# A change to a kernel

A Trainium2 kernel in raw Bass. Each change is traced through the code before it is run; then its result is given, and at the end why.

## The inputs

From the reference program:

~~~python
kernel_name = 'mk_decoder_preln_d1_seqx_r8_1b7959'
~~~

The reference program's inputs, by name, type and shape:

~~~text
x: float32 [128, 64, 128]
ctx_1024: float32 [128, 64, 128]
L0_attn_wq: float32 [128, 128]
L0_attn_bq: float32 [128]
L0_attn_wk: float32 [128, 128]
L0_attn_bk: float32 [128]
L0_attn_wv: float32 [128, 128]
L0_attn_bv: float32 [128]
L0_attn_wo: float32 [128, 128]
L0_attn_bo: float32 [128]
L0_xattn_Wq: float32 [128, 128]
L0_xattn_bq: float32 [128]
L0_xattn_Wk: float32 [128, 128]
L0_xattn_bk: float32 [128]
L0_xattn_Wv: float32 [128, 128]
L0_xattn_bv: float32 [128]
L0_xattn_Wo: float32 [128, 128]
L0_xattn_bo: float32 [128]
L0_ffn_norm_scale: float32 [128]
L0_ffn_w_router: float32 [8, 128]
L0_ffn_w_up: float32 [8, 512, 128]
L0_ffn_w_down: float32 [8, 128, 256]
~~~

## The kernel

This version passes the check below. Parts that the changes do not touch are left out, as marked.

~~~python
from contextlib import ExitStack
import math
import concourse.bass as bass
from concourse import mybir
F32, BF16 = mybir.dt.float32, mybir.dt.bfloat16
I32, U32 = mybir.dt.int32, mybir.dt.uint32
ALU = mybir.AluOpType
ACT = mybir.ActivationFunctionType
AX = mybir.AxisListType
P = 128
B, L, E, H = 128, 64, 128, 16
D = E // H
T = B * L
NT = T // P
GT = 4
NG = NT // GT
GW = GT * P
NE, HID, TOPK = 8, 256, 2
LAGS = 5
NPAIR = NE * (NE - 1) // 2
NPW = 32
NXI = NPAIR
XS = NXI // 2
UNROLL = 8
NX = 8
AHEAD = 5
PACK = 4
W_E = 2 * HID + 2 * E
ROW = E + 7
DEST, EXPERT, GATE, SLOPE, MEAN = E, E + 1, E + 3, E + 5, E + 6
NTAB = 4
BATCHES = [(0, 4), (4, 4), (8, 3), (11, 3), (14, 2)]
CHOICE = [7, 11, 14, 16, 18]
PAIRED = [8, 12, 15, 17, 18]
COUNTED = [9, 13, 16, 18, 18]
RANKED = [10, 14, 17, 19, 19]
STORED = [11, 12, 13]
LOADED = [4, 5, 6, 7, 8, 9, 10, 11]
NB = len(BATCHES)
MAXB = max(ng for _, ng in BATCHES) * GT
SEL_SCORED, SEL_GAP, SEL_PICKED = 6, 9, 15
NSORT = 16
PRE, EARLY_V = 5, 2
LN_EPS, ATT_EPS, RMS_EPS = 1e-5, 1e-6, 1e-6
DIAG_PARTS = [(0, 8), (8, 14)]
EARLY_B = 2 * GT * DIAG_PARTS[-1][1]
OCT = P // (B - EARLY_B)
PITCH = L * (2 * L + 1)
HALF = E // 2
def need(eng, sem, count):
    if not (isinstance(count, int) and count <= 0):
        eng.wait_ge(sem, count)
def bcast_rows(ap, rows, first, width):
    return bass.AP(ap.tensor, first, [[0, rows], [1, width]])
def build(nc, x, ctx_t, ctx_r, wqkv_p, b_all, wo, wq2, wk2, wv2t, wo2, bq2, bk2, bv2, scale, w_router, w_experts,
          tri, stri, ident, iota, dest, walk, place, late_in, out):
    with ExitStack() as ctx:
        def sb(name, shape, dt=F32):
            return ctx.enter_context(nc.sbuf_tensor(name, shape, dt))
        def sem(name):
            return ctx.enter_context(nc.semaphore(name))
        def sems(name, n):
            return [sem(f"{name}{i}") for i in range(n)]
        gram_d = nc.dram_tensor("gram_d", (B * L * 2 * L,), F32).ap()
        gram_t = nc.dram_tensor("gram_t", ((B - EARLY_B) * PITCH,), F32).ap()
        prob_d = nc.dram_tensor("prob_d", (B * 2 * L,), F32).ap()
        xs_d = nc.dram_tensor("xs_d", (T, ROW), F32).ap()
# ... lines 68 to 93 left out
        NBIAS = 2 * E
# ... lines 95 to 100 left out
        X = sb("X", [P, NT, E])
        st_a, mv_a = sb("st_a", [P, GT, 6]), [sb(f"mv_a{i}", [P, GT, 2]) for i in range(2)]
        ve_a, rs_a = sb("ve_a", [P, GT]), [sb(f"rs_a{i}", [P, GT]) for i in range(2)]
        mr_a, nb_a = sb("mr_a", [P, GT]), [sb(f"nb_a{i}", [P, GT]) for i in range(2)]
        xh = sb("xh", [P, GT, E])
# ... lines 106 to 113 left out
        R = sb("R", [P, (D + 1) * E])
# ... lines 115 to 117 left out
        on = sb("on", [P, GT, E])
        oT = sb("oT", [P, GW])
        st_c, mv_c = sb("st_c", [P, GT, 6]), [sb(f"mv_c{i}", [P, GT, 2]) for i in range(2)]
        ve_c, rs_c = sb("ve_c", [P, GT]), [sb(f"rs_c{i}", [P, GT]) for i in range(2)]
        mr_c, nb_c = sb("mr_c", [P, GT]), [sb(f"nb_c{i}", [P, GT]) for i in range(2)]
        xh2 = sb("xh2", [P, GT, E])
        last_mr = sb("last_mr", [P, GT // 2])
        x2T, k2T = sb("x2T", [P, GW]), sb("k2T", [P, GW])
        ct = [sb(f"ct{i}", [P, GW]) for i in range(2)]
        gd = [sb(f"gd{i}", [P, GT, 2, L]) for i in range(2)]
        mean, mean_early, mean_late = (sb(n, [P, L]) for n in ("mean", "mean_early", "mean_late"))
        top8 = sb("top8", [P, 8])
        keep, away, scores = sb("keep", [P, L]), sb("away", [P, L]), sb("scores", [P, L])
# ... lines 131 to 141 left out
        def u_of(g):
            return u_early[g] if g < PRE - 2 else u[g % 2]
# ... lines 144 to 169 left out
            def __init__(self, p):
                def tile(at, width):
                    first_col = (p * (7 * NE + 2 * NPAIR) + at) * MAXB
                    return shared[:, first_col:first_col + width * MAXB].rearrange("p (m w) -> p m w", m=MAXB)
                self.equal, self.cand, self.masked = (tile(i * NE, NE) for i in range(3))
                self.chosen = [tile((3 + i) * NE, NE) for i in range(TOPK)]
                self.either = tile(5 * NE, 2 * NE).rearrange("p m (c e) -> p m c e", c=2)
                self.pos, self.mine = tile(7 * NE, NPAIR), tile(7 * NE + NPAIR, NPAIR)
        selection = [Selection(p) for p in range(2)]
        pair_row = shared[:, 0:NT * NPAIR].rearrange("p (t c) -> p t c", c=NPAIR)
        PAIRS = NSORT // 2
        def halves(ap, *dims):
            names = " ".join("abcd"[:len(dims)])
            return ap.bitcast(BF16).rearrange(f"p ({names}) -> p {names}", **dict(zip("abcd", dims)))
        is_low = [halves(shared[:, i * PAIRS * P:(i + 1) * PAIRS * P], PAIRS, P, 2) for i in range(2)]
        SORT = 2 * PAIRS * P
# ... lines 186 to 191 left out
        LATE = NX * (ROW + E)
# ... lines 193 to 201 left out
        def psum(name, banks=1):
            return ctx.enter_context(nc.psum_tensor(name, [P, banks * 512], F32))
# ... lines 204 to 212 left out
        x_in = sems("x_in", 2)
        ct_in = sems("ct_in", 2)
        a_st, a_mv, a_ve, a_rs, a_xh = sem("a_st"), sem("a_mv"), sem("a_ve"), sem("a_rs"), sem("a_xh")
        a_ex = sem("a_ex")
        a_mr, a_nb, c_mr, c_nb = sem("a_mr"), sem("a_nb"), sem("c_mr"), sem("c_nb")
# ... lines 218 to 220 left out
        c_den, c_rden, c_on, c_tr, c_oT, c_y, c_x1, c_st, c_mv, c_ve, c_rs = (
            sem(n) for n in ("c_den", "c_rden", "c_on", "c_tr", "c_oT", "c_y", "c_x1", "c_st", "c_mv", "c_ve", "c_rs"))
        d_xh, d_tr, d_xT, d_k, d_kT, d_gram, d_gd = (
            sem(n) for n in ("d_xh", "d_tr", "d_xT", "d_k", "d_kT", "d_gram", "d_gd"))
        w_mean, w_ch, kk_ch, kk_mm, kk_w = (sem(n) for n in ("w_mean", "w_ch", "kk_ch", "kk_mm", "kk_w"))
        gram_out = sems("gram_out", 2)
        last_nb = sem("last_nb")
        diag_in, mean_ch, mean_mm, prob_e = sem("diag_in"), sem("mean_ch"), sem("mean_mm"), sem("prob_e")
        prob_out, circ_0, circ_in = sem("prob_out"), sem("circ_0"), sems("circ_in", 2)
        fold_wide, fold_mm, fold_w, fold_ch = (sem(n) for n in ("fold_wide", "fold_mm", "fold_w", "fold_ch"))
        e_v, e_u, e_y, e_x2, e_st, e_mv, e_ve, e_rs = (
            sem(n) for n in ("e_v", "e_u", "e_y", "e_x2", "e_st", "e_mv", "e_ve", "e_rs"))
        e_root, e_nb, e_vr, e_ms = sem("e_root"), sem("e_nb"), sem("e_vr"), sem("e_ms")
# ... lines 234 to 250 left out
        b_vo = vo3[:].unsqueeze(1).broadcast_to([P, GT, E])
        def settle(eng):
            eng.sem_inc(settled, 1)
        def grp(n, i=None):
            if i is None:
                return n, n % 2, n // 2
            return 2 * i + n, n % 2, i + n // 2
        FIRST, LAST = -2, NG + 1
        def slots(eng, slot):
            for n in range(FIRST, 4):
                slot(n, None)
            with eng.Fori(2, (NG - 2) // 2) as i:
                slot(0, i)
                slot(1, i)
            for n in range(NG - 2, LAST + 1):
                slot(n, None)
        def stage(n, i, shift):
            if i is None and not 0 <= n + shift < NG:
                return None
            return grp(n + shift, i)
        def pairs(eng, count, body):
            body(0)
            with eng.Fori(1, count) as i:
                body(i)
        def cross_slots(slot):
            for n in range(-1, NG + 4):
                slot(n)
        def cross_stage(n, shift):
            return grp(n + shift) if 0 <= n + shift < NG else None
        def batches_at(slots, n):
            return [(b, GT * g, GT * ng) for b, (g, ng) in enumerate(BATCHES) if slots[b] == n]
        def expert_stage(n, i, shift):
            j, m = n + shift, NXI + n + shift
            if i is None:
                return (j, m - XS, m % NX, m // NX) if -XS <= j < NT else None
            return UNROLL * i + j, UNROLL * i + m - XS, m % NX, UNROLL // NX * i + m // NX
        def items_of(i, j):
            return (1,) if i is None and j == -XS else (0, 1)
        def new_pair(j):
            return [((2 * (j + XS) + h) % NX, (2 * (j + XS) + h) // NX) for h in range(2)]
        def expert_of(load, packs, n, i, shift, h):
            at = n if i is None else UNROLL * i + n
            if n < 0:
                c, k = 0, n + shift
            else:
                c, k = n % UNROLL // PACK, n % PACK
            if k == 0 and h == 0:
                packs[c] = load(pack_i[0:1, dyn(at + shift + 1, 1)], min_val=0, max_val=(NE * NE) ** PACK - 1)
            return (packs[c] >> (6 * k + 3 * h)) & (NE - 1)
        def expert_slots(eng, slot):
            for n in range(-XS - 2, UNROLL):
                slot(n, None)
            with eng.Fori(1, NT // UNROLL - 1) as i:
                for n in range(UNROLL):
                    slot(n, i)
            for n in range(NT - UNROLL, NT + 1):
                slot(n, None)
# ... lines 308 to 310 left out
        def _(sp):
            def x_load(i):
                for k in range(2):
                    need(sp, x_in[k], i * 16)
                    sp.dma_start(X[:, bass.ds((2 * i + k) * GT, GT), :],
                                 x[:, bass.ds((2 * i + k) * GT, GT), :]).then_inc(x_in[k], 16)
            x_load(0)
            n_w = 0
            for dst, src in ((wqkv[:], wqkv_p), (id_s[:], ident), (b_wide, bcast_rows(b_all, P, 0, 3 * E)),
                             (bias_f, bcast_rows(b_all, 3, 3 * E, NBIAS))):
                sp.dma_start(dst, src).then_inc(const_in, 16)
            for dst, src in ((wo_s[:], wo), (wq2_s[:], wq2), (wk2_s[:], wk2), (wv2t_s[:], wv2t),
                             (wo2_s[:], wo2), (bq2_s[:], bq2), (bk2_s[:], bk2), (bv2_s[:], bv2), (scale_s[:], scale),
                             (wr_s[:], w_router), (tris_s[:], tri), (stri_s[:], stri),
                             (iota_s[:], iota), (dest_s[:], dest), (walk_s[:], walk), (place_s[:], place),
                             (late_of, late_in)):
                sp.dma_start(dst, src).then_inc(w_in, 16)
                n_w += 16
            assert n_w == N_W
# ... lines 330 to 333 left out
            def gram_store(g, p, r):
                sp.wait_ge(d_gd, g + 1)
                settle(sp)
                need(sp, gram_out[p], 16 * r)
                sp.dma_start(bass.AP(gram_d.tensor, g * (GT * P * 2 * L), [[2 * L, P], [P * 2 * L, GT], [1, 2 * L]]),
                             gd[p][:].rearrange("p t a b -> p t (a b)")).then_inc(gram_out[p], 16)
            def gram_and_context(i):
                for k in range(2):
                    g, p, r = grp(k, i)
                    gram_store(g, p, r)
                    sp.wait_ge(d_k, g + 1)
                    sp.dma_start(ct[p][:], ctx_t[:, bass.ds((g + 2) * GW, GW)]).then_inc(ct_in[p], 16)
            def diagonals(first, last):
                for k in range(2):
                    sp.wait_ge(gram_out[k], 16 * last // 2)
                a, n = first * 2 * GT, (last - first) * 2 * GT
                sp.dma_start(diag[a:a + n], bass.AP(gram_d.tensor, a * L * 2 * L, [[L * 2 * L, n], [2 * L + 1, L], [1, L]])
                             ).then_inc(diag_in, 16)
# ... lines 352 to 357 left out
            def ctx_load(g, p, r):
                sp.dma_start(ct[p][:], ctx_r[:, dyn(g * GW, GW)]).then_inc(ct_in[p], 16)
# ... lines 360 to 376 left out
            def circ_load(g, p, r):
                for h in range(2 if g >= 2 else 1):
                    src = bass.AP(prob_d.tensor, g * (GT * 2 * 2 * L) + (h * 2 * L + 1), [[1, L], [2 * 2 * L, GT], [1, L]])
                    sp.dma_start(circ[p][h * L:(h + 1) * L, :, h * L:(h + 1) * L], src).then_inc(circ_in[p], 16)
# ... lines 381 to 387 left out
            def row_store(g):
                b = next(b for b, (gb, ng) in enumerate(BATCHES) if gb <= g < gb + ng)
                t = GT * g
                sp.wait_ge(f_xr, t + GT)
                sp.wait_ge(e_ms, 2 * b + 2)
                sp.wait_ge(s_gate, 2 * b + 3)
                sp.dma_start(bass.AP(xs_d.tensor, t * P * ROW, [[ROW, P], [P * ROW, GT], [1, ROW]]),
                             xs[:, t:t + GT, :]).then_inc(xs_out, 16)
# ... lines 396 to 409 left out
        def _(pool):
# ... lines 411 to 420 left out
            pool.wait_ge(setup, 3)
            def variance(g, p, stats, seen, ve, ve_sem, rs, rs_sem, normed):
                need(pool, rs_sem, g)
                pool.wait_ge(seen, GT * g + GT)
                settle(pool)
                nc.gpsimd.tensor_scalar(ve[:], stats[p][:, :, 1], 1.0, LN_EPS, ALU.mult, ALU.add).then_inc(ve_sem, 1)
            def root(g, p, stats, seen, ve, ve_sem, rs, rs_sem, normed):
                pool.wait_ge(ve_sem, g + 1)
                need(pool, normed, GT * (g - 1))
                nc.gpsimd.tensor_tensor(rs[p][:], ve[:], power[:], ALU.pow).then_inc(rs_sem, 1)
            def features(g, p, r, k):
                t = GT * g + k
                pool.wait_ge(a_ex, t + 1)
                need(pool, b_mul, t - 2 * GT + 1)
                need(pool, b_dots, 2 * (g - 1) - 1)
                need(pool, a_outer, t - 2 * GT + 1)
                nc.gpsimd.tensor_tensor(qk[p][:, k, :], ex[k % 2][:], rl[k % 2][:], ALU.add).then_inc(a_f, 1)
            def outer_product(g, p, r, k):
                t = GT * g + k
                pool.wait_ge(a_f, t + 1)
                pool.wait_ge(a_pev, 3 * t + 3)
                need(pool, b_run, t - GT + 1)
                kk = qk[p][:, k, E:2 * E].rearrange("p (h d) -> p h d", h=H)
                vv = v8[k % 2][:].rearrange("p (h e) -> p h e", h=H)
                nc.gpsimd.tensor_tensor(
                    outer[k].rearrange("p (h e d) -> p h e d", h=H, e=D), vv.unsqueeze(3).broadcast_to([P, H, D, D]),
                    kk.unsqueeze(2).broadcast_to([P, H, D, D]), ALU.mult).then_inc(a_outer, 1)
            def slot(n, i):
                a0, a1, c = stage(n, i, 2), stage(n, i, 1), stage(n, i, -1)
                of_a = a0 and (a0[0], a0[1], mv_a, a_mv, ve_a, a_ve, rs_a, a_rs, a_xh)
                of_c = c and (c[0], c[1], mv_c, c_mv, ve_c, c_ve, rs_c, c_rs, d_xh)
                if i is None and n == -1:
                    pool.wait_ge(bias_ch, 8)
                if a1:
                    features(*a1, 0)
                if a0:
                    variance(*of_a)
                if a1:
                    outer_product(*a1, 0)
                    features(*a1, 1)
                if a0:
                    root(*of_a)
                if a1:
                    outer_product(*a1, 1)
                    features(*a1, 2)
                if c:
                    variance(*of_c)
                if a1:
                    outer_product(*a1, 2)
                    features(*a1, 3)
                if c:
                    root(*of_c)
                if a1:
                    outer_product(*a1, 3)
            slots(pool, slot)
            for k in range(2):
                nc.gpsimd.memset(circ[k][:], 0.0).then_inc(circ_0, 1)
            def cross_slot(n):
                e = cross_stage(n, 0)
                if e:
                    g, p, r = e
# ... lines 482 to 487 left out
                    pool.wait_ge(e_ve, 2 * g + 1)
                    nc.gpsimd.tensor_tensor(rs_e[:, 0, own], vv_e[:, 0, own], power2[:, 0], ALU.pow).then_inc(e_root, 1)
                    pool.wait_ge(e_root, g + 1)
                    nc.gpsimd.tensor_tensor(mr_e[:, own], mv_e[:, own, 0], rs_e[:, 0, own], ALU.mult).then_inc(e_mr, 1)
                    pool.wait_ge(e_mr, g + 1)
                    nc.gpsimd.tensor_scalar(nb_e[:, own], mr_e[:, own], -1.0, None, ALU.mult).then_inc(e_nb, 1)
                    pool.wait_ge(e_ve, 2 * g + 2)
                    nc.gpsimd.tensor_tensor(rs_e[:, 1, own], vv_e[:, 1, own], power2[:, 1], ALU.pow).then_inc(e_rs, 1)
            cross_slots(cross_slot)
            def gather(m):
                q = m % NX
                if m >= NXI + NX:
                    pool.wait_ge(yg_out[(m - NXI) % NX], 16 * ((m - NXI) // NX))
                elif m >= NX:
                    pool.wait_ge(x_tr, (m - NX) // 2 + 1)
                    pool.wait_ge(x_eq, 2 * ((m - NX) // 2) + 2)
                rows = row_u[:, NT + m:NT + m + 1] if m < NXI else row_u[:, m - NXI:m - NXI + 1]
                nc.gpsimd.indirect_dma_start(xg[q], None, xs_d[:, :], bass.IndirectOffsetOnAxis(ap=rows, axis=0)
                                             ).then_inc(xg_in[q], 16)
            def write_rows(j):
                q = j % NX
                pool.wait_ge(x_y, XS + j + 1)
                settle(pool)
                nc.gpsimd.indirect_dma_start(
                    out[:, :], bass.IndirectOffsetOnAxis(ap=xg[(NXI + j) % NX][:, DEST:DEST + 1].bitcast(U32), axis=0),
                    yg[q], None).then_inc(yg_out[q], 16)
# ... lines 514 to 527 left out
        def _(act):
            v_halves = bass.AP(bank[1][:].tensor, 0, [[512, P], [HALF + 2 * E, 2], [1, HALF]])
            def a_evac_xT(g, p, r):
                act.wait_ge(a_tr, g + 1)
                need(act, a_proj, GT * g)
                nc.scalar.activation(xT[:], bank[5][:], ACT.Copy).then_inc(a_xT, 1)
            def a_evac_proj(g, p, r, k):
                t = GT * g + k
                act.wait_ge(a_proj, t + 1)
                need(act, a_f, t - 1)
                nc.scalar.activation(ex[k % 2][:], bank[1][:, HALF:HALF + 2 * E], ACT.Relu, scale=-1.0).then_inc(a_pev, 1)
                nc.scalar.activation(rl[k % 2][:], bank[1][:, HALF:HALF + 2 * E], ACT.Relu).then_inc(a_pev, 1)
                need(act, a_outer, t - 1)
                nc.scalar.activation(v8[k % 2][:].rearrange("p (c x) -> p c x", c=2), v_halves, ACT.Copy).then_inc(a_pev, 1)
                act.wait_ge(a_pev, 3 * t + 1)
                nc.scalar.activation(ex[k % 2][:], ex[k % 2][:], ACT.Exp, scale=-1.0).then_inc(a_ex, 1)
            def denominators(g, p, r):
                act.wait_ge(b_dots, 2 * g + 2)
                nc.scalar.activation(den[:], den[:], ACT.Copy, bias=ATT_EPS).then_inc(c_den, 1)
            def negative_mean(g, p, mv, mv_sem, mr, mr_sem):
                act.wait_ge(mv_sem, GT * g + GT)
                nc.scalar.activation(mr[:], mv[p][:, :, 0], ACT.Copy, scale=-1.0).then_inc(mr_sem, 1)
            def norm(g, p, rs, rs_sem, mr, mr_sem, nb, nb_sem, dst, dst_sem, own=GT):
                act.wait_ge(rs_sem, g + 1)
                act.wait_ge(mr_sem, g + 1)
                for k in range(own):
                    nc.scalar.activation(nb[p][:, k:k + 1], mr[:, k:k + 1], ACT.Copy, bias=1.0, scale=rs[p][:, k:k + 1]).then_inc(nb_sem, 1)
                for k in range(own):
                    act.wait_ge(nb_sem, GT * g + k + 1)
                    nc.scalar.activation(dst[:, k, :], X[:, bass.ds(GT * g + k, 1), :].rearrange("p a b -> p (a b)"),
                                         ACT.Identity, bias=nb[p][:, k:k + 1], scale=rs[p][:, k:k + 1]).then_inc(dst_sem, 1)
            def slot(n, i):
                a0, a1, b, c, d = (stage(n, i, s) for s in (2, 1, 0, -1, -2))
                if i is None and n == 1:
                    act.wait_ge(kk_mm, 1)
                    nc.scalar.activation(wkk[:], bank[6][:, 0:E + 1], ACT.Copy).then_inc(kk_w, 1)
                if i is None and n == NG:
                    act.wait_ge(fold_mm, 1)
                    nc.scalar.activation(wvo_s[:], bank[1][:, 0:E], ACT.Copy).then_inc(fold_w, 1)
                if a1:
                    a_evac_xT(*a1)
                if d:
                    negative_mean(d[0], d[1], mv_c, c_mv, mr_c, c_mr)
                if a1:
                    a_evac_proj(*a1, 0)
                if c:
                    act.wait_ge(c_tr, c[0] + 1)
                    need(act, c_y, c[0])
                    nc.scalar.activation(oT[:], bank[5][:], ACT.Copy).then_inc(c_oT, 1)
                if a1:
                    a_evac_proj(*a1, 1)
                if d:
                    g, p, r = d
                    need(act, d_tr, g)
                    norm(g, p, rs_c, c_rs, mr_c, c_mr, nb_c, c_nb, xh2, d_xh, GT // 2 if i is None and g == NG - 1 else GT)
                if d:
                    act.wait_ge(d_k, d[0] + 1)
                    need(act, d_gram, d[0])
                    nc.scalar.activation(k2T[:], bank[4][:], ACT.Identity, bias=wkk[:, E:E + 1]).then_inc(d_kT, 1)
                    act.wait_ge(d_tr, d[0] + 1)
                    nc.scalar.activation(x2T[:], bank[5][:], ACT.Copy).then_inc(d_xT, 1)
                if a1:
                    a_evac_proj(*a1, 2)
                if b:
                    denominators(*b)
                if a0:
                    g, p, r = a0
                    need(act, a_tr, g)
                    negative_mean(g, p, mv_a, a_mv, mr_a, a_mr)
                    norm(g, p, rs_a, a_rs, mr_a, a_mr, nb_a, a_nb, xh, a_xh)
                if a1:
                    a_evac_proj(*a1, 3)
                if d:
                    g, p, r = d
                    act.wait_ge(d_gram, g + 1)
                    need(act, gram_out[p], 16 * r)
                    nc.scalar.activation(gd[p][:], bank[6][:, 0:GT * L].rearrange("p (t l) -> p t l", t=GT)
                                         .unsqueeze(2).broadcast_to([P, GT, 2, L]), ACT.Copy, scale=1.0 / E).then_inc(d_gd, 1)
            slots(act, slot)
            act.wait_ge(d_gd, NG)
# ... lines 608 to 610 left out
            def copy_u(g):
                act.wait_ge(e_v, g + 1)
                if g >= PRE:
                    act.wait_ge(e_y, g - 1)
                nc.scalar.activation(u_of(g).rearrange("p t e -> p (t e)") if g < PRE - 2 else
                                     u[g % 2][:].rearrange("p t e -> p (t e)"), bank[g % 2][:], ACT.Copy).then_inc(e_u, 1)
            for g in range(EARLY_V):
                copy_u(g)
            act.wait_ge(mean_ch, MEAN_EXP)
            nc.scalar.activation(prob[:], scores[:], ACT.Exp, bias=neg_max[:, 0:1]).then_inc(prob_e, 1)
            for g in range(EARLY_V, PRE - 1):
                copy_u(g)
# ... lines 623 to 628 left out
            def cross_slot(n):
# ... lines 630 to 634 left out
                if f:
                    g = f[0]
                    act.wait_ge(f_tr, g + 1)
                    need(act, f_sc, g)
                    nc.scalar.activation(xrT[:], bank[3][:], ACT.Copy).then_inc(f_xT, 1)
                if m and m[0] < NG - 2:
                    rows_of(m[0])
# ... lines 642 to 648 left out
            def rows_of(g):
                act.wait_ge(e_nb, g + 1)
                for t in range(GT * g, GT * g + GT):
                    nc.scalar.activation(xs[:, t, 0:E], X[:, t, :], ACT.Identity, bias=nb_e[:, t:t + 1],
                                         scale=rs_e[:, 0, t:t + 1]).then_inc(f_xr, 1)
            def clear(g):
                if g == 0:
                    act.wait_ge(made, 2)
                act.wait_ge(f_xr, GT * g + GT)
                nc.scalar.activation(X[:, GT * g:GT * g + GT, :].rearrange("p t e -> p (t e)"),
                                     zero[:, 0:1].broadcast_to([P, GW]), ACT.Copy).then_inc(cleared, 1)
            cross_slots(cross_slot)
            for b in range(NT // NSORT):
                act.wait_ge(o_tile, b + 1)
                need(act, o_mm, b - 1)
                nc.scalar.activation(is_row[b % 2][:, :, 0], is_tile[b % 2], ACT.Copy, scale=row_of).then_inc(o_part, 1)
            packs_act = [None, None]
            def expert_slot(n, i):
# ... lines 667 to 669 left out
                if xt:
# ... lines 671 to 674 left out
                    cols = slice(items_of(i, j)[0] * P if new else 0, (1 + new) * P)
                    nc.scalar.activation(xgT[p][:, cols], bank[0][:, cols], ACT.Copy, scale=scale_s[:, 0:1]).then_inc(x_xT, 1)
                if xt and (i is not None or xt[0] >= 0):
                    j, t, q, r = xt
                    act.wait_ge(x_up, 2 * t - 2)
                    nc.scalar.activation(w_tile[n % 2][0], w_s[:, dyn(held[0] * W_E, 2 * HID)], ACT.Copy).then_inc(x_wa, 1)
                for h in range(2):
                    if up and h in items_of(i, up[0]):
# ... lines 683 to 687 left out
                    if h == 0 and xt and (i is not None or xt[0] >= 0):
                        nc.scalar.activation(w_tile[n % 2][1][:, 0:HID], w_s[:, dyn(held[1] * W_E, HID)], ACT.Copy).then_inc(x_wa, 1)
                if own and (i is not None or own[0] >= 0):
                    j, t, q, r = own
                    p = n % 2
                    need(act, x_z, j - 1)
                    nc.scalar.activation(xl[p], xg[q][:, 0:E], ACT.Identity, scale=xg[q][:, SLOPE:SLOPE + 1],
                                         bias=xg[q][:, MEAN:MEAN + 1]).then_inc(x_xl, 1)
            expert_slots(act, expert_slot)
        @block.vector
        def _(dve):
            def fold_projection():
                dve.wait_ge(const_in, 64)
                dve.wait_ge(w_mean, 1)
                nc.vector.tensor_tensor(b_wide, b_wide, bank[1][:, 0:3 * E], ALU.subtract).then_inc(w_ch, 1)
                dve.wait_ge(w_ch, 1)
                nc.vector.scalar_tensor_tensor(wqkv[:], b_wide, 1.0 / E, wqkv[:], ALU.mult, ALU.add).then_inc(w_ch, 1)
            def fold_queries():
                nc.vector.tensor_reduce(q_shift[:, 0:1], wq2_s[:], AX.X, ALU.add).then_inc(kk_ch, 1)
                dve.wait_ge(kk_ch, 1)
                nc.vector.tensor_tensor(q_shift[:, 1:2], bq2_s[:], q_shift[:, 0:1], ALU.subtract).then_inc(kk_ch, 1)
                dve.wait_ge(kk_ch, 2)
                nc.vector.tensor_scalar(q_shift[:, 2:3], q_shift[:, 1:2], 1.0 / E, None, ALU.mult).then_inc(kk_ch, 1)
                dve.wait_ge(kk_ch, 3)
                nc.vector.tensor_scalar(wq2_s[:], wq2_s[:], q_shift[:, 2:3], None, ALU.add).then_inc(kk_ch, 1)
            def split_biases():
                n = 0
                def step(ins):
                    nonlocal n
                    n += 1
                    ins.then_inc(bias_ch, 1)
                    dve.wait_ge(bias_ch, n)
                step(nc.vector.tensor_copy(bias_p[0][:], bias_f))
                step(nc.vector.tensor_tensor(bias_r, bias_f, bias_p[0][:], ALU.subtract))
                step(nc.vector.tensor_copy(bias_p[1][:], bias_r))
                step(nc.vector.tensor_tensor(bias_a, bias_r, bias_p[1][:], ALU.subtract))
                step(nc.vector.tensor_copy(bias_p[2][:], bias_a))
                step(nc.vector.tensor_scalar(bias_b, bias_p[0][:], id_s[0:3, 0:1], None, ALU.mult))
                step(nc.vector.scalar_tensor_tensor(bias_r, bias_p[1][:], id_s[0:3, 1:2], bias_b, ALU.mult, ALU.add))
                dve.wait_ge(padded, 2)
                step(nc.vector.scalar_tensor_tensor(bias3[0:3, :], bias_p[2][:], id_s[0:3, 2:3], bias_r, ALU.mult, ALU.add))
            def stats(g, p, st, st_sem, mv, mv_sem, seen, per_group):
                need(dve, mv_sem, GT * g)
                settle(dve)
                for k in range(GT):
                    nc.vector.bn_stats(st[:, k, :], X[:, bass.ds(GT * g + k, 1), :].rearrange("p a b -> p (a b)")
                                       ).then_inc(st_sem, 1)
            def moments(g, p, st, st_sem, mv, mv_sem, seen, per_group):
                dve.wait_ge(st_sem, GT * g + GT)
                need(dve, seen, per_group * (g - 1))
                settle(dve)
                for k in range(GT):
                    nc.vector.bn_aggr(mv[p][:, k, :], st[:, k, :]).then_inc(mv_sem, 1)
            def stats_e(g):
                need(dve, e_mv, GT * g)
                for k in range(GT):
                    nc.vector.bn_stats(st_e[:, k, :], X[:, GT * g + k, :]).then_inc(e_st, 1)
                dve.wait_ge(e_st, GT * g + GT)
                for k in range(GT):
                    nc.vector.bn_aggr(mv_e[:, GT * g + k, :], st_e[:, k, :]).then_inc(e_mv, 1)
            def times_q(g, p, r, k):
                t = GT * g + k
                need(dve, b_red, t)
                dve.wait_ge(b_run, t + 1)
                qq = qk[p][:, k, 0:E].rearrange("p (h d) -> p h d", h=H)
                nc.vector.tensor_tensor(
                    R[:, 0:D * E].rearrange("p (h e d) -> p h e d", h=H, e=D),
                    run[k % 2][:].rearrange("p (h e d) -> p h e d", h=H, e=D),
                    qq.unsqueeze(2).broadcast_to([P, H, D, D]), ALU.mult).then_inc(b_mul, 1)
            def sum_heads(g, p, r, k):
                t = GT * g + k
                dve.wait_ge(b_mul, t + 1)
                if k == 0:
                    need(dve, c_on, g - 1)
                nc.vector.tensor_reduce(num[p][:, k, :], R[:, 0:D * E].rearrange("p (x d) -> p x d", d=D), AX.X, ALU.add
                                        ).then_inc(b_red, 1)
            def key_dots(g, p, r):
                dve.wait_ge(b_keys, g + 1)
                nc.vector.tensor_tensor(
                    zq[:].rearrange("p (k c x) -> p c k x", k=GT, c=2), bank[4][:].rearrange("p (c k x) -> p c k x", c=2, k=GT),
                    qk[p][:, :, 0:E].rearrange("p k (c x) -> p c k x", c=2), ALU.mult).then_inc(b_dots, 1)
            def sum_dots(g, p, r):
                dve.wait_ge(b_dots, 2 * g + 1)
                need(dve, c_rden, g)
                nc.vector.tensor_reduce(den[:], zq[:].rearrange("p (x d) -> p x d", d=D), AX.X, ALU.add).then_inc(b_dots, 1)
            def split_fold():
                dve.wait_ge(fold_mm, 1)
                n = 0
                def step(ins):
                    nonlocal n
                    n += 1
                    ins.then_inc(fold_ch, 1)
                    dve.wait_ge(fold_ch, n)
                step(nc.vector.tensor_copy(vo_f[:], bank[4][0:3, 0:E]))
                step(nc.vector.tensor_copy(vo_p[0][:], vo_f[:]))
                step(nc.vector.tensor_tensor(vo_r[:], vo_f[:], vo_p[0][:], ALU.subtract))
                step(nc.vector.tensor_copy(vo_p[1][:], vo_r[:]))
                step(nc.vector.tensor_tensor(vo_a[:], vo_r[:], vo_p[1][:], ALU.subtract))
                step(nc.vector.tensor_copy(vo_p[2][:], vo_a[:]))
                step(nc.vector.tensor_scalar(vo_b[:], vo_p[0][:], id_s[0:3, 0:1], None, ALU.mult))
                step(nc.vector.scalar_tensor_tensor(vo_r[:], vo_p[1][:], id_s[0:3, 1:2], vo_b[:], ALU.mult, ALU.add))
                step(nc.vector.scalar_tensor_tensor(vo3[0:3, :], vo_p[2][:], id_s[0:3, 2:3], vo_r[:], ALU.mult, ALU.add))
            def inverses(g, p, r):
                dve.wait_ge(c_den, g + 1)
                need(dve, d_gd, g - 1)
                need(dve, c_x1, g)
                nc.vector.reciprocal(rden, den[:]).then_inc(c_rden, 1)
            def quotients(g, p, r):
                dve.wait_ge(c_rden, g + 1)
                need(dve, c_tr, g)
                dve.wait_ge(b_red, GT * g + GT)
                nc.vector.tensor_tensor(
                    on[:].rearrange("p t (h d) -> p (t h) d", h=H), num[p][:].rearrange("p t (h d) -> p (t h) d", h=H),
                    rden.unsqueeze(2).broadcast_to([P, GT * H, D]), ALU.mult).then_inc(c_on, 1)
            def add_attention(g, p, r):
                dve.wait_ge(c_y, g + 1)
                dve.wait_ge(a_xh, GT * g + GT)
                xg = X[:, bass.ds(GT * g, GT), :]
                nc.vector.tensor_tensor(xg, xg, bank[6][:].rearrange("p (t e) -> p t e", t=GT), ALU.add
                                        ).then_inc(c_x1, 1)
            def slot(n, i):
                a0, a1, b, c = (stage(n, i, s) for s in (2, 1, 0, -1))
                if b:
                    times_q(*b, 0)
                    sum_heads(*b, 0)
                if c:
                    if i is None and c[0] == 0:
                        dve.wait_ge(kk_w, 1)
                    inverses(*c)
                if b:
                    times_q(*b, 1)
                if c:
                    quotients(*c)
                if b:
                    key_dots(*b)
                if a0:
                    g, p, r = a0
                    dve.wait_ge(x_in[p], 16 * r + 16)
                    stats(g, p, st_a, a_st, mv_a, a_mv, a_nb, GT)
                if b:
                    sum_heads(*b, 1)
                    sum_dots(*b)
                if a0:
                    moments(a0[0], a0[1], st_a, a_st, mv_a, a_mv, a_nb, GT)
                if i is None and n == FIRST:
                    fold_projection()
                    split_biases()
                if i is None and n == -1:
                    dve.wait_ge(w_in, N_W)
                    nc.vector.tensor_copy(bv2_wide[:], bv2_s[:, 0:1].broadcast_to([P, P])).then_inc(fold_wide, 1)
                    fold_queries()
                if i is None and n == NG:
                    split_fold()
                if b:
                    times_q(*b, 2)
                if c:
                    add_attention(*c)
                if b:
                    sum_heads(*b, 2)
                if c:
                    dve.wait_ge(c_x1, c[0] + 1)
                    stats(c[0], c[1], st_c, c_st, mv_c, c_mv, c_nb, GT)
                if b:
                    times_q(*b, 3)
                if c:
                    moments(c[0], c[1], st_c, c_st, mv_c, c_mv, c_nb, GT)
                if b:
                    sum_heads(*b, 3)
            slots(dve, slot)
            dve.wait_ge(w_in, N_W)
            nc.vector.tensor_copy(xs[:, :, DEST:DEST + 1].bitcast(U32), dest_s[:].unsqueeze(2)).then_inc(s_gate, 1)
            nc.vector.tensor_scalar(wr_s[:], wr_s[:], scale_s[:, 0:1], None, ALU.mult).then_inc(setup, 1)
            nc.vector.tensor_copy(stri_b[:], stri_s[:]).then_inc(setup, 1)
            nc.vector.tensor_scalar(select[:, 0:NT], iota_s[:, 0:NT], tile_of_row, row_weight, ALU.is_equal, ALU.mult).then_inc(setup, 1)
            nc.vector.tensor_copy(iota2[:], iota_s[:, 0:P].unsqueeze(2).broadcast_to([P, P, 2])).then_inc(setup, 1)
            nc.vector.tensor_copy(tile2[:], iota_s[:, 0:NT]).then_inc(setup, 1)
            nc.vector.tensor_copy(ones_b[:], ones_f[:]).then_inc(setup, 1)
            nc.vector.tensor_scalar(rev[:], iota_s[:, 0:NE], -1.0, float(NE), ALU.mult, ALU.add).then_inc(setup, 1)
            dve.wait_ge(setup, 10)
            dve.wait_ge(s_used, 1)
            dve.wait_ge(made, 3)
            def last_rows(g, p):
                half = slice(GT // 2, GT)
                dve.wait_ge(c_mr, g + 1)
                dve.wait_ge(c_rs, g + 1)
                nc.vector.tensor_tensor(last_mr[:], mr_c[:, half], rs_c[p][:, half], ALU.mult).then_inc(last_nb, 1)
                dve.wait_ge(last_nb, 1)
                nc.vector.tensor_scalar(nb_c[p][:, half], last_mr[:], 1.0, None, ALU.add).then_inc(last_nb, 1)
                dve.wait_ge(last_nb, 2)
                dve.wait_ge(d_tr, g)
                for k in range(GT // 2, GT):
                    nc.vector.tensor_scalar(xh2[:, k, :], X[:, GT * g + k, :], rs_c[p][:, k:k + 1], nb_c[p][:, k:k + 1],
                                            ALU.mult, ALU.add).then_inc(d_xh, 1)
            last_rows(NG - 1, (NG - 1) % 2)
            n = 0
            def mean_step(ins, wait=True):
                nonlocal n
                n += 1
                ins.then_inc(mean_ch, 1)
                if wait:
                    dve.wait_ge(mean_ch, n)
# ... lines 889 to 912 left out
            def tiles(ap, m, w):
                return ap.unsqueeze(1).broadcast_to([P, m, w])
            def each(ap, m, w):
                return ap.unsqueeze(2).broadcast_to([P, m, w])
# ... lines 917 to 1010 left out
            def r_step(ins, wait=True):
                nonlocal n
                n += 1
                ins.then_inc(r_ch, 1)
                if wait:
                    dve.wait_ge(r_ch, n)
# ... lines 1017 to 1039 left out
                def pairs_by(ap, width):
                    return ap[:, own].rearrange("p (a k) -> p a k", k=2).unsqueeze(2).broadcast_to([P, PAIRS, width, 2])
                def column(width):
                    return iota2[:, 0:width, :].unsqueeze(1).broadcast_to([P, PAIRS, width, 2])
# ... lines 1044 to 1152 left out
        def _(pe):
            def mm(o, l, r, start=True, stop=True):
                return nc.tensor.matmul(o, l, r, start=start, stop=stop, skip_group_check=True)
            def transposes(o, src):
                for k in range(GT):
                    last = nc.tensor.transpose(o[:, k * P:(k + 1) * P], src[:, k, :], id_s[:])
                return last
            def running_sums(g, p, r, k):
                t = GT * g + k
                pe.wait_ge(a_outer, t + 1)
                need(pe, b_mul, t - 1)
                settle(pe)
                for c in range(2):
                    for row in range(2):
                        own, to = slice(row * L, row * L + L), (row + c) % 2 * L
                        last = mm(run[k % 2][to:to + L, c * 512:c * 512 + 512], tri_s[own, own],
                                  outer[k][own, c * 512:c * 512 + 512])
                last.then_inc(b_run, 1)
            def key_sums(g, p, r):
                pe.wait_ge(a_f, GT * g + GT)
                need(pe, b_dots, 2 * g - 1)
                need(pe, d_kT, g - 2)
                mm(bank[4][:, 0:GT * HALF], tri_s, qk[p][:, :, E:E + HALF])
                mm(bank[4][:, GT * HALF:2 * GT * HALF], tri_f, qk[p][:, :, E + HALF:2 * E]).then_inc(b_keys, 1)
            def project(g, p, r, k):
                t = GT * g + k
                if k == 0:
                    pe.wait_ge(a_xT, g + 1)
                need(pe, a_pev, 3 * t)
                mm(bank[1][:, 0:2 * E], xT[:, k * P:(k + 1) * P], wqkv[:, 0:2 * E])
                for h in range(2):
                    last = mm(bank[1][h * L:h * L + L, 2 * E:3 * E], xT[:, k * P + (1 - h) * L:k * P + (1 - h) * L + L],
                              wqkv[:, 2 * E:3 * E])
                last.then_inc(a_proj, 1)
            def keep_warm(of, times):
                for _ in range(times):
                    mm(bank[of][:], ones3[:], ones3[:].unsqueeze(1).broadcast_to([P, 512 // P, P]))
            def slot(n, i):
# ... lines 1191 to 1202 left out
                if a1:
                    pe.wait_ge(a_xh, GT * a1[0] + GT)
                    need(pe, a_xT, a1[0])
                    need(pe, d_xT, a1[0] - 3)
                    transposes(bank[5], xh).then_inc(a_tr, 1)
                if b:
                    running_sums(*b, 1)
# ... lines 1210 to 1254 left out
                if d:
                    g, p, r = d
                    if i is None and g == NG - 1:
                        keep_warm(2, 6)
                    pe.wait_ge(d_xh, GT * g + GT)
                    transposes(bank[5], xh2).then_inc(d_tr, 1)
                    if i is None and g == NG - 1:
# ... lines 1262 to 1287 left out
            def v_product(g, p, r):
                pe.wait_ge(ct_in[p], 16 * (NG // 2 + 1) + 16 * r)
                need(pe, e_u, g - 1)
                mm(bank[p][:], ones3[:], b_vo, True, False)
                for k in range(GT):
                    last = mm(bank[p][:, k * P:(k + 1) * P], ct[p][:, k * P:(k + 1) * P], wvo_s[:], False, k == GT - 1)
                last.then_inc(e_v, 1)
# ... lines 1295 to 1382 left out
            def down_weights(n, i, h, k):
                if i is None and n < 0:
                    return w_s[:, NEW_EXPERT[2 * (n + XS) + h] * W_E + 2 * HID + k * E:][:, 0:E]
                if k == 0:
                    experts[h] = expert_of(nc.tensor.value_load, packs_pe, n, i, 0, h)
                return w_s[:, 2 * HID + k * E:][:, dyn(experts[h] * W_E, E)]
            experts = [None, None]
            def up_weights(n, i, h, c):
                if i is None and n + 1 < 0:
                    return w_s[:, NEW_EXPERT[2 * (n + 1 + XS) + h] * W_E + c * P:][:, 0:P]
                return w_tile[(n + 1) % 2][h][:, c * P:(c + 1) * P]
            def turn_rows(i, tr):
                j, t, q, r = tr
                new = i is None and j < 0
                need(pe, x_xT, t)
                for h, (qq, rr) in enumerate(new_pair(j) if new else [(q, r)]):
                    if not new or h in items_of(i, j):
                        pe.wait_ge(xg_in[qq], 16 * rr + (16 if qq > 0 else 0))
                        last = nc.tensor.transpose(bank[0][:, h * P:(h + 1) * P], xg[qq][:, 0:E], id_s[:])
                last.then_inc(x_tr, 1)
# ... lines 1403 to 1451 left out
PAIR_AT, HELD, FRESH = pair_walk()
NEW_EXPERT = [held[h] for held, h in zip(HELD, FRESH)]
START_READY = 4
TILE_READY = START_READY + 4
ROWS_READY = TILE_READY + 9
BEGUN_READY = ROWS_READY + 6
MASK_READY = BEGUN_READY + 5
PACK_READY = MASK_READY + 3 + PACK
N_W = 17 * 16
MEAN_READY = 2
MEAN_EXP = MEAN_READY + 7
MEAN_STEPS = MEAN_EXP + 4
_NAMES = ("x", "ctx_t", "ctx_r", "wqkv_p", "b_all", "wo", "wq2", "wk2", "wv2t", "wo2", "bq2", "bk2", "bv2", "scale",
# ... lines 1465 to 1476 left out
    before = np.zeros((NPAIR + 1, NPAIR))
    for k, pair in enumerate(PAIR_AT):
        before[k + 1:, pair] = 1
    def ends(k, h):
        return next((m for m in range(k + 1, NPAIR) if FRESH[m] == h), NPAIR)
# ... lines 1482 to 1515 left out
def kernel(**inputs):
# ... lines 1517 to 1522 left out
    args = [nc.dram_tensor(f"in_{n}", arrays[n].shape, _mybir.dt.from_np(arrays[n].dtype), kind="ExternalInput").ap()
            for n in _NAMES]
    out = nc.dram_tensor("out_x", (T, E), F32, kind="ExternalOutput").ap()
# ... lines 1526 to 1530 left out
~~~

## The check

Each version is built for the chip and then run in the instruction-level simulator with its race detector on. The run must end, and the outputs must be finite and agree with the reference within bounds. A version can fail by a data race, a semaphore race, a deadlock, NaN or inf, wrong values, a read of memory that it has not written, or a refusal by the build. The simulator fills memory that was never written with NaN and refuses most reads of bytes that still belong to an earlier tile. The race detector takes semaphore waits and drains, with what follows from them, as order. Queue order serves between TensorE's matmuls and transposes, except in the row-tile case below; on another engine it does not order a compute instruction's write after an earlier compute instruction's read, whatever the distance. It also counts as data races, when nothing orders them, two engines on one PSUM bank and 32-partition quadrant, reads included; two matmuls from different row tiles of one tiling mode into one bank and quadrant; and two Pool instructions in which different Q7 cores both read or both write the same 16 partitions, the cores being counted from each operand's start partition. A wait on an engine's compute instruction covers its earlier compute instructions. Most reads of SBUF or PSUM bytes last written under another tensor's name are refused, padding included.

## Change 1, to the kernel above

~~~diff
--- before.py
+++ after.py
@@ -121,7 +121,6 @@
         ve_c, rs_c = sb("ve_c", [P, GT]), [sb(f"rs_c{i}", [P, GT]) for i in range(2)]
         mr_c, nb_c = sb("mr_c", [P, GT]), [sb(f"nb_c{i}", [P, GT]) for i in range(2)]
         xh2 = sb("xh2", [P, GT, E])
-        last_mr = sb("last_mr", [P, GT // 2])
         x2T, k2T = sb("x2T", [P, GW]), sb("k2T", [P, GW])
         ct = [sb(f"ct{i}", [P, GW]) for i in range(2)]
         gd = [sb(f"gd{i}", [P, GT, 2, L]) for i in range(2)]
@@ -224,7 +223,6 @@
             sem(n) for n in ("d_xh", "d_tr", "d_xT", "d_k", "d_kT", "d_gram", "d_gd"))
         w_mean, w_ch, kk_ch, kk_mm, kk_w = (sem(n) for n in ("w_mean", "w_ch", "kk_ch", "kk_mm", "kk_w"))
         gram_out = sems("gram_out", 2)
-        last_nb = sem("last_nb")
         diag_in, mean_ch, mean_mm, prob_e = sem("diag_in"), sem("mean_ch"), sem("mean_mm"), sem("prob_e")
         prob_out, circ_0, circ_in = sem("prob_out"), sem("circ_0"), sems("circ_in", 2)
         fold_wide, fold_mm, fold_w, fold_ch = (sem(n) for n in ("fold_wide", "fold_mm", "fold_w", "fold_ch"))
@@ -428,6 +426,15 @@
                 pool.wait_ge(ve_sem, g + 1)
                 need(pool, normed, GT * (g - 1))
                 nc.gpsimd.tensor_tensor(rs[p][:], ve[:], power[:], ALU.pow).then_inc(rs_sem, 1)
+            def mean_times_root(g, p, mv, rs, rs_sem, mr, mr_sem, nb_sem):
+                pool.wait_ge(rs_sem, g + 1)
+                need(pool, nb_sem, g)
+                nc.gpsimd.tensor_tensor(mr[:], mv[p][:, :, 0], rs[p][:], ALU.mult).then_inc(mr_sem, 1)
+            def shift(g, p, mr, mr_sem, nb, nb_sem, normed):
+                pool.wait_ge(mr_sem, g + 1)
+                need(pool, normed, GT * (g - 1))
+                settle(pool)
+                nc.gpsimd.tensor_scalar(nb[p][:], mr[:], -1.0, 1.0, ALU.mult, ALU.add).then_inc(nb_sem, 1)
             def features(g, p, r, k):
                 t = GT * g + k
                 pool.wait_ge(a_ex, t + 1)
@@ -446,32 +453,41 @@
                     outer[k].rearrange("p (h e d) -> p h e d", h=H, e=D), vv.unsqueeze(3).broadcast_to([P, H, D, D]),
                     kk.unsqueeze(2).broadcast_to([P, H, D, D]), ALU.mult).then_inc(a_outer, 1)
             def slot(n, i):
-                a0, a1, c = stage(n, i, 2), stage(n, i, 1), stage(n, i, -1)
+                a0, a1, c, d = (stage(n, i, k) for k in (2, 1, -1, -2))
                 of_a = a0 and (a0[0], a0[1], mv_a, a_mv, ve_a, a_ve, rs_a, a_rs, a_xh)
                 of_c = c and (c[0], c[1], mv_c, c_mv, ve_c, c_ve, rs_c, c_rs, d_xh)
                 if i is None and n == -1:
                     pool.wait_ge(bias_ch, 8)
                 if a1:
                     features(*a1, 0)
+                if d:
+                    mean_times_root(d[0], d[1], mv_c, rs_c, c_rs, mr_c, c_mr, c_nb)
+                if a1:
+                    outer_product(*a1, 0)
+                if d:
+                    shift(d[0], d[1], mr_c, c_mr, nb_c, c_nb, d_xh)
+                if a1:
+                    features(*a1, 1)
+                    outer_product(*a1, 1)
+                    features(*a1, 2)
                 if a0:
                     variance(*of_a)
                 if a1:
-                    outer_product(*a1, 0)
-                    features(*a1, 1)
+                    outer_product(*a1, 2)
                 if a0:
                     root(*of_a)
                 if a1:
-                    outer_product(*a1, 1)
-                    features(*a1, 2)
+                    features(*a1, 3)
+                if a0:
+                    mean_times_root(a0[0], a0[1], mv_a, rs_a, a_rs, mr_a, a_mr, a_nb)
                 if c:
                     variance(*of_c)
-                if a1:
-                    outer_product(*a1, 2)
-                    features(*a1, 3)
+                if a0:
+                    shift(a0[0], a0[1], mr_a, a_mr, nb_a, a_nb, a_xh)
+                if a1:
+                    outer_product(*a1, 3)
                 if c:
                     root(*of_c)
-                if a1:
-                    outer_product(*a1, 3)
             slots(pool, slot)
             for k in range(2):
                 nc.gpsimd.memset(circ[k][:], 0.0).then_inc(circ_0, 1)
@@ -544,16 +560,9 @@
             def denominators(g, p, r):
                 act.wait_ge(b_dots, 2 * g + 2)
                 nc.scalar.activation(den[:], den[:], ACT.Copy, bias=ATT_EPS).then_inc(c_den, 1)
-            def negative_mean(g, p, mv, mv_sem, mr, mr_sem):
-                act.wait_ge(mv_sem, GT * g + GT)
-                nc.scalar.activation(mr[:], mv[p][:, :, 0], ACT.Copy, scale=-1.0).then_inc(mr_sem, 1)
-            def norm(g, p, rs, rs_sem, mr, mr_sem, nb, nb_sem, dst, dst_sem, own=GT):
-                act.wait_ge(rs_sem, g + 1)
-                act.wait_ge(mr_sem, g + 1)
+            def norm(g, p, rs, nb, nb_sem, dst, dst_sem, own=GT):
+                act.wait_ge(nb_sem, g + 1)
                 for k in range(own):
-                    nc.scalar.activation(nb[p][:, k:k + 1], mr[:, k:k + 1], ACT.Copy, bias=1.0, scale=rs[p][:, k:k + 1]).then_inc(nb_sem, 1)
-                for k in range(own):
-                    act.wait_ge(nb_sem, GT * g + k + 1)
                     nc.scalar.activation(dst[:, k, :], X[:, bass.ds(GT * g + k, 1), :].rearrange("p a b -> p (a b)"),
                                          ACT.Identity, bias=nb[p][:, k:k + 1], scale=rs[p][:, k:k + 1]).then_inc(dst_sem, 1)
             def slot(n, i):
@@ -566,8 +575,6 @@
                     nc.scalar.activation(wvo_s[:], bank[1][:, 0:E], ACT.Copy).then_inc(fold_w, 1)
                 if a1:
                     a_evac_xT(*a1)
-                if d:
-                    negative_mean(d[0], d[1], mv_c, c_mv, mr_c, c_mr)
                 if a1:
                     a_evac_proj(*a1, 0)
                 if c:
@@ -579,7 +586,7 @@
                 if d:
                     g, p, r = d
                     need(act, d_tr, g)
-                    norm(g, p, rs_c, c_rs, mr_c, c_mr, nb_c, c_nb, xh2, d_xh, GT // 2 if i is None and g == NG - 1 else GT)
+                    norm(g, p, rs_c, nb_c, c_nb, xh2, d_xh, GT // 2 if i is None and g == NG - 1 else GT)
                 if d:
                     act.wait_ge(d_k, d[0] + 1)
                     need(act, d_gram, d[0])
@@ -593,8 +600,7 @@
                 if a0:
                     g, p, r = a0
                     need(act, a_tr, g)
-                    negative_mean(g, p, mv_a, a_mv, mr_a, a_mr)
-                    norm(g, p, rs_a, a_rs, mr_a, a_mr, nb_a, a_nb, xh, a_xh)
+                    norm(g, p, rs_a, nb_a, a_nb, xh, a_xh)
                 if a1:
                     a_evac_proj(*a1, 3)
                 if d:
@@ -806,7 +812,7 @@
                 nc.vector.tensor_tensor(xg, xg, bank[6][:].rearrange("p (t e) -> p t e", t=GT), ALU.add
                                         ).then_inc(c_x1, 1)
             def slot(n, i):
-                a0, a1, b, c = (stage(n, i, s) for s in (2, 1, 0, -1))
+                a0, b, c = (stage(n, i, k) for k in (2, 0, -1))
                 if b:
                     times_q(*b, 0)
                     sum_heads(*b, 0)
@@ -818,17 +824,17 @@
                     times_q(*b, 1)
                 if c:
                     quotients(*c)
+                if a0:
+                    g, p, r = a0
+                    dve.wait_ge(x_in[p], 16 * r + 16)
+                    stats(g, p, st_a, a_st, mv_a, a_mv, a_mr, 1)
                 if b:
                     key_dots(*b)
                 if a0:
-                    g, p, r = a0
-                    dve.wait_ge(x_in[p], 16 * r + 16)
-                    stats(g, p, st_a, a_st, mv_a, a_mv, a_nb, GT)
+                    moments(a0[0], a0[1], st_a, a_st, mv_a, a_mv, a_mr, 1)
                 if b:
                     sum_heads(*b, 1)
                     sum_dots(*b)
-                if a0:
-                    moments(a0[0], a0[1], st_a, a_st, mv_a, a_mv, a_nb, GT)
                 if i is None and n == FIRST:
                     fold_projection()
                     split_biases()
@@ -840,19 +846,18 @@
                     split_fold()
                 if b:
                     times_q(*b, 2)
+                    sum_heads(*b, 2)
                 if c:
                     add_attention(*c)
                 if b:
-                    sum_heads(*b, 2)
+                    times_q(*b, 3)
                 if c:
                     dve.wait_ge(c_x1, c[0] + 1)
-                    stats(c[0], c[1], st_c, c_st, mv_c, c_mv, c_nb, GT)
-                if b:
-                    times_q(*b, 3)
-                if c:
-                    moments(c[0], c[1], st_c, c_st, mv_c, c_mv, c_nb, GT)
+                    stats(c[0], c[1], st_c, c_st, mv_c, c_mv, c_mr, 1)
                 if b:
                     sum_heads(*b, 3)
+                if c:
+                    moments(c[0], c[1], st_c, c_st, mv_c, c_mv, c_mr, 1)
             slots(dve, slot)
             dve.wait_ge(w_in, N_W)
             nc.vector.tensor_copy(xs[:, :, DEST:DEST + 1].bitcast(U32), dest_s[:].unsqueeze(2)).then_inc(s_gate, 1)
@@ -867,13 +872,7 @@
             dve.wait_ge(s_used, 1)
             dve.wait_ge(made, 3)
             def last_rows(g, p):
-                half = slice(GT // 2, GT)
-                dve.wait_ge(c_mr, g + 1)
-                dve.wait_ge(c_rs, g + 1)
-                nc.vector.tensor_tensor(last_mr[:], mr_c[:, half], rs_c[p][:, half], ALU.mult).then_inc(last_nb, 1)
-                dve.wait_ge(last_nb, 1)
-                nc.vector.tensor_scalar(nb_c[p][:, half], last_mr[:], 1.0, None, ALU.add).then_inc(last_nb, 1)
-                dve.wait_ge(last_nb, 2)
+                dve.wait_ge(c_nb, g + 1)
                 dve.wait_ge(d_tr, g)
                 for k in range(GT // 2, GT):
                     nc.vector.tensor_scalar(xh2[:, k, :], X[:, GT * g + k, :], rs_c[p][:, k:k + 1], nb_c[p][:, k:k + 1],
~~~

### Trace

1. The hunks, in order.
 - The allocation `last_mr` goes.
 - The semaphore `last_nb` goes.
 - Pool gains `mean_times_root` (reads `mv[p]`, `rs[p]`, writes `mr`, increments `a_mr`/`c_mr`) and `shift` (reads `mr`, writes `nb[p]`, increments `a_nb`/`c_nb`).
 - Pool's `slot` gets a stage `d` (shift -2) and a new order among `features`, `outer_product`, `variance`, `root` and the two new helpers.
 - ACT loses `negative_mean` and the per-column `nb` writes; `norm` now waits only on `nb_sem` at g + 1.
 - ACT's `slot` loses the two `negative_mean` calls and changes the `norm` arguments.
 - DVE's `slot` moves `stats`/`moments` of a0 and c, and passes `a_mr`, 1 and `c_mr`, 1 as the seen counter.
 - `last_rows` waits on `c_nb` and reads `nb_c` as Pool wrote it.

2. Removed names. `last_mr` and `last_nb` were used only in `last_rows` in the printed lines, and those uses are deleted. The waits that go with the removed blocks are `mv_sem`, `rs_sem` and `mr_sem` on ACT, and `c_mr`, `c_rs` and `last_nb` on DVE. Is `rs[p]` still ordered before its readers in `norm`? `shift` increments `nb_sem` after Pool waited `mr_sem`, whose instruction followed `pool.wait_ge(rs_sem, g + 1)`. So `act.wait_ge(nb_sem, g + 1)` implies `rs[p]` has landed. The same chain serves `last_rows`, with `c_nb` at 16 for g = 15.

3. Arithmetic and operands. Before, nb = rs * (-mean) + 1. Now `mr` = mean * rs, and `shift` gives mr * -1 + 1, the same value. Pool reads and writes only SBUF here: `mv[p][:, :, 0]` is [P, 4] with step 2, `rs[p]` and `mr` are [P, 4]. The engine can execute these; no PSUM operand appears.

4. Buffer reuse. `mr` is single: group g overwrites it after `need(pool, nb_sem, g)`, which means `shift` of g-1 has finished its read. `nb[p]` of group g waits `normed` at 4(g-1), that is, `norm` of group g-2 is finished. `mv[p]` of group g waits `a_mr` at g-1, so `mean_times_root` of g-2 is done; the `variance` read of g-2 came earlier on Pool and is covered through `ve_sem`, `rs_sem`. `rs[p]` of group g is overwritten by `root` after `normed` at 4(g-1), and the Pool read of g-2 was waited on through `mr_sem`. `st` of group g waits `mv_sem` at 4g. The data orders close.

5. Semaphore counts. Their printed users are `norm` (g + 1), `mean_times_root` (g) and `last_rows` (g + 1), all in the new unit. `a_mr` and `c_mr` still rise by 1 per group. The last group, 15, reaches stage `d` at n = 17, and `slots` runs n through LAST = 17, so `c_nb` can reach 16.

6. Does the new Pool order agree with ACT's order? First trip, n = -2: `stage(-2, None, 2)` gives group 0 for a0; a1 is group -1, hence None; c and d are None. Pool runs `variance`, `root`, `mean_times_root`, `shift` for group 0 with no `features` in between. ACT at n = -2 runs `norm` for group 0, waiting `a_nb` >= 1, and Pool supplies it. DVE supplies `a_mv` = 4 from `moments`. This slot finishes.

7. Next trip, n = -1: a0 is group 1, a1 is group 0, and b, c, d are None. Pool's order is now `features(0)`, `outer_product(0)`, `features(1)`, `outer_product(1)`, `features(2)`, `variance(a0)`, `outer_product(2)`, `root(a0)`, `features(3)`, `mean_times_root(a0)`, `shift(a0)`, `outer_product(3)`.
 ACT's order is `a_evac_xT`, `a_evac_proj` 0, 1, 2, then `norm` for a0, then `a_evac_proj(*a1, 3)`.

8. Question: can Pool's `features(*a1, 3)` pass before ACT's `norm`? It executes `pool.wait_ge(a_ex, t + 1)` with t = 4*0 + 3, so `a_ex` >= 4. The printed increment of `a_ex` is the Exp activation at the end of `a_evac_proj`, one per k. After k = 0, 1, 2 the count is 3. The fourth comes only from `a_evac_proj(*a1, 3)`.

9. That call stands on ACT after `norm(g, p, rs_a, nb_a, a_nb, xh, a_xh)` with g = 1, whose first line is `act.wait_ge(nb_sem, g + 1)`: `a_nb` >= 2. The count is 1 from slot -2. The second increment is `shift(a0[0], ...)` of group 1 on Pool, issued behind `features(*a1, 3)` in Pool's stream. Pool waits for `a_ex` = 4, ACT waits for `a_nb` = 2, and each stands in front of the other's producer. Both are in-order instruction streams, so neither goes past its wait.

10. Could another increment break the ring? `a_nb` is raised only inside Pool's `shift` for the a side, since ACT's per-column increments were removed. `a_ex` is raised only in `a_evac_proj`. Both `slot` functions (Pool and ACT) are printed in full; the PE's `slot` is partly left out, but it would have to increment one of these two to help, and PE's products are other semaphores (`a_tr`, `a_proj`). Before the change ACT needed only `a_rs` from `root(a0)`, which Pool issued before `features(2)`, and `mr` came from ACT itself, so no ring existed.

11. Is any earlier stop possible? Up to this point: PE transposes group 0 after `a_xh` = 4; ACT's evacuations 0 to 2 need `a_f` at t-1 and `a_outer` at t-1. For t = 2 the counts are 1, met by Pool's item 0. `a_pev` has what `outer_product(2)` needs, 3*2 + 3 = 9, after evacuation 2. `variance(a0)` needs `a_mv` >= 8 from DVE's slot -1, whose `moments` waits `a_mr` at 0, thus not at all. So execution reaches the ring with finite data and ordered accesses.

12. The remaining places. Pool's `outer_product(3)` after `shift` and `c`'s `variance`/`root` would be reached later. DVE's moved `sum_heads(*b, 2)` before `add_attention` and `stats` before `key_dots` keep their own waits. `add_attention` still waits `a_xh` at 4g + 4, met in an earlier slot. No data fault shows there, but none of this is reached beyond the second slot.

13. Weighing: the ring at n = -1 is independent of schedule, since both sides are fixed queue orders and counts 3 and 1 cannot reach 4 and 2. No race or wrong value was found ahead of it. The forecast is a deadlock between Pool's `a_ex` wait and ACT's `a_nb` wait.

Verdict before the run: it deadlocks (chance of passing: 2 in 100).

### Result

The version deadlocked.

~~~text
DeadlockException: Deadlock detected!
simulate(): machine quiescent with 11 timeline(s) still parked — deadlock:
  Core 0: ACT waits for PL, PL waits for ACT.
  The program has branches, so an instruction said to be still to come may never run.
  Core 0: ACT is stuck at I-1913 (Activation, kernel.py:566): a_nb (Sem117) is 1 and must be >= 2. PL I-427 (TensorScalarPtr, kernel.py:437) would add 1, but comes 4 instructions after I-421, where PL is stuck; 6 more instructions would add to it.
  Core 0: PL is stuck at I-421 (TensorTensor, kernel.py:444): a_ex (Sem115) is 3 and must be >= 4. ACT I-1924 (Activation, kernel.py:559) would add 1, but comes 8 instructions after I-1913, where ACT is stuck; 28 more instructions would add to it.
  Core 0: DVE is stuck at I-3977 (TensorTensor, kernel.py:759): b_run (Sem126) is 1 and must be >= 2. PE I-7069 (Matmult, kernel.py:1154) would add 1, but comes 9 instructions after I-7059, where PE is stuck; 30 more instructions would add to it.
  Core 0: SP is stuck at I-111 (EventSemaphore, just before k
~~~

## Trying a fix

Step 9 found the ring. PL I-421 is group 0's `features(*a1, 3)`, at `a_ex` 3 of 4; ACT I-1913 is group 1's `norm`, at `a_nb` 1 of 2. Pool's `features(*a1, 3)` must stand behind `shift(a0)`.

~~~diff
--- before.py
+++ after.py
@@ -477,6 +477,4 @@
                 if a0:
                     root(*of_a)
-                if a1:
-                    features(*a1, 3)
                 if a0:
                     mean_times_root(a0[0], a0[1], mv_a, rs_a, a_rs, mr_a, a_mr, a_nb)
@@ -486,4 +484,5 @@
                     shift(a0[0], a0[1], mr_a, a_mr, nb_a, a_nb, a_xh)
                 if a1:
+                    features(*a1, 3)
                     outer_product(*a1, 3)
                 if c:
~~~

Pool now issues `shift(a0)` needing only ACT's evacuations 0 to 2, so `norm` can pass and the fourth `a_ex` follows. No count changes. The d side is already ordered this way. The remaining risk is `variance(*of_c)` ahead of `shift(a0)`: it ties `norm` to DVE's last `moments` and so to PE's `running_sums(*b, 3)`, whose place is left out but likely independent of `norm`. A race hidden behind the deadlock could also show. Chance of passing: 86 in 100.

The patched version passed the check.

The run confirms that the fourth `features` call behind `shift(a0)` lets every slot finish, and that the deadlock hid no second fault which the check sees; the patched version was not run on a chip. The patch cures the ring and keeps the whole change. It gives up issuing `features(*a1, 3)` ahead of `variance(*of_c)`. Moving ACT's `a_evac_proj(*a1, 3)` before the a0 `norm` would also open this ring; that was not run, and it too rests on left-out lines of PE's `slot`. The forecast's word on PE's left-out order was a guess.

## Why change 1 failed

The rule comes from the code and the message: an engine stops at a wait and reaches none of its later instructions, so each producer must stand ahead of any wait that needs its consumer's later work.

In the first passing kernel `norm` waited for `a_rs` and `a_mr`. Pool issued `root` before `features(*a1, 2)`, and ACT computed `mr_a` and `nb_a` itself.

A chip would hang too: the Trainium skill names an unsatisfiable set of semaphore waits as a kernel hang (not run).

The trace in hindsight. Steps 8 and 9 decided it, and they hold. Step 10 names the left-out part of PE's `slot` as a limit; the message settles that doubt, since for these two waits it names a Pool and an ACT instruction as the producers still to come. Step 11's claim that nothing stops earlier agrees with the run.

Steps 4 and 12 on buffer reuse and the reordered DVE work name no second fault; the patched version leaves those DVE lines as they are and it passed.

To carry over. When work moves from one engine to another inside an interleaved slot, write both engines' orders side by side for the first slot where both stages are live. Check that each moved producer stands before any wait that depends on work its consumer issues later.
